# Image block with state-space scans, channel attention and windowed depthwise convolutions

A Trainium2 kernel in raw Bass, and a series of changes to it. Each change is traced through the code, then its result is given.

The kernel works through an image in phases; each phase opens its own semaphores, runs one stream per engine inside a `Block`, and closes with `end_phase`, which clears the semaphores and meets an all-engine barrier. `scan_layer` runs K = 4 directions over NCH = 8 chunks of T = 512 pixels, with the first and last chunk of each direction peeled and the six between them in a `Fori`; directions 2 and 3 walk the chunks downwards. `layer3_windows` runs once for each entry of `WINS`: Pool unfolds windows from `xc`, the sync engine moves them through a DRAM scratch into patches, and the tensor, scalar and vector engines convolve, gate and fold them back. For the overlapping windows (nw = 12, step 5, k = 9), `icnt` reuses the bytes of `xc` once `unfolded` has reached k, and the folded image is multiplied by it at the end. Within a phase only the explicit `wait_ge` calls order the engines and the DMAs.

## The inputs

The reference program's inputs, by name, type and shape:

~~~text
x: float32 [8, 192, 64, 64]
L0_conv_ln_g: float32 [192]
L0_conv_ln_b: float32 [192]
L0_conv_p1_w: float32 [192, 192]
L0_conv_p1_b: float32 [192]
L0_conv_p2in_w: float32 [192, 192]
L0_conv_p2in_b: float32 [192]
L0_conv_dw_w: float32 [192, 1, 3, 3]
L0_conv_dw_b: float32 [192]
L0_conv_x_proj_w: float32 [4, 44, 192]
L0_conv_dt_proj_w: float32 [4, 192, 12]
L0_conv_dt_proj_b: float32 [4, 192]
L0_conv_A_log: float32 [4, 192, 16]
L0_conv_Dp: float32 [4, 192]
L0_conv_on_g: float32 [192]
L0_conv_on_b: float32 [192]
L0_conv_ca_w1: float32 [12, 192]
L0_conv_ca_b1: float32 [12]
L0_conv_ca_w2: float32 [192, 12]
L0_conv_ca_b2: float32 [192]
L1_conv_norm_w: float32 [192]
L1_conv_norm_b: float32 [192]
L1_conv_w_in: float32 [384, 192]
L1_conv_ssm_in_w: float32 [384, 192]
L1_conv_x_proj_w: float32 [4, 28, 192]
L1_conv_dt_w: float32 [4, 192, 12]
L1_conv_dt_b: float32 [4, 192]
L1_conv_A_logs: float32 [768, 8]
L1_conv_Ds: float32 [768]
L1_conv_out_norm_w: float32 [192]
L1_conv_out_norm_b: float32 [192]
L1_conv_ssm_out_w: float32 [192, 192]
L1_conv_w_out: float32 [192, 192]
L2_conv_x_proj_weight: float32 [4, 38, 192]
L2_conv_dt_projs_weight: float32 [4, 192, 6]
L2_conv_dt_projs_bias: float32 [4, 192]
L2_conv_A_logs: float32 [768, 16]
L2_conv_Ds: float32 [768]
L2_conv_ln_g: float32 [1, 192, 1, 1]
L2_conv_ln_b: float32 [1, 192, 1, 1]
L3_conv_w1: float32 [64, 192]
L3_conv_b1: float32 [64]
L3_conv_w2: float32 [64, 64]
L3_conv_b2: float32 [64]
L3_conv_w3: float32 [192, 192]
L3_conv_b3: float32 [192]
L3_conv_wpos: float32 [64, 1, 3, 3]
L3_conv_bpos: float32 [64]
L3_conv_wse1: float32 [4, 64]
L3_conv_wse2: float32 [64, 4]
~~~

## The kernel

This version passes the check below. Parts that the changes do not touch are left out, as marked.

~~~python
from contextlib import ExitStack
from types import SimpleNamespace
import numpy as np
import concourse.bass as bass
from concourse import mybir
ALU = mybir.AluOpType
ACT = mybir.ActivationFunctionType
AX = mybir.AxisListType
F32 = mybir.dt.float32
BF16 = mybir.dt.bfloat16
NIMG, C, H, W = 8, 192, 64, 64
L = H * W
HC = C // 2
T = 512
NCH = L // T
ROWS = T // W
K = 4
NS = 16
CG = 128 // NS
NG = C // CG
NGH = NG // 2
NQ = C // 32
PADW = W + 2
EPS = 1e-5
SMALL = 0.00390625
CB = 64
WINS = ((4, 16, 16), (8, 8, 8), (12, 5, 9))
# ... lines 28 to 34 left out
PRE_W, PRE_N = columns([("p1", 2 * C), ("p2", 2 * C), ("g", 2), ("b", 2), ("p1b", 2), ("p2b", 2),
                        ("dw", 18), ("dwb", 2), ("D", 2 * K), ("mean", HC)])
SCAN_W, SCAN_N = columns([("wb", 2 * K * 128), ("wc", 2 * K * 128), ("dtb", 2 * K)])
RANK_N = 2 * K * C
# ... lines 39 to 44 left out
def semaphores(nc, stack, names):
    return SimpleNamespace(**{n: stack.enter_context(nc.semaphore(n)) for n in names.split()})
def end_phase(nc, sems):
    for s in vars(sems).values():
        nc.gpsimd.sem_clear(s)
    nc.all_engine_barrier()
class Carver:
    def __init__(self, arena):
        self.arena, self.at = arena, 0
# ... lines 54 to 58 left out
def halves(ap, n):
    return ap.rearrange("p (h t) -> p h t", h=2, t=n)
def chunk(ap3, i):
    return ap3[:, :, bass.ds(i * T, T)]
# ... lines 63 to 72 left out
LN_SEMS = "ln_mean ln_centered ln_square ln_var ln_std ln_rstd ln_normed ln_out"
# ... lines 74 to 101 left out
def layer0_before(nc, t, b):
# ... lines 103 to 112 left out
    with ExitStack() as stack:
        S = semaphores(nc, stack, LN_SEMS + " weights image cleared gate_conv branch_conv gate_done gate_stored "
                       "branch_padded taps_summed silu_done dsum_done init_done")
        with nc.Block() as block:
            @block.sync
            def _(sp):
                sp.dma_start(wt, t.pre_w).then_inc(S.weights, 16)
                sp.dma_start(x, t.x_in[b].rearrange("(h p) l -> p h l", h=2)).then_inc(S.image, 16)
                with sp.Fori(0, NCH) as i:
                    sp.wait_ge(S.gate_done, i + 1)
                    sp.dma_start(t.gate_scratch[:, :, bass.ds(i * T, T)], gate).then_inc(S.gate_stored, 16)
                sp.wait_ge(S.gate_stored, 16 * NCH)
            @block.gpsimd
            def _(pool):
                nc.gpsimd.memset(pad, 0.0).then_inc(S.cleared, 1)
            @block.tensor
            def _(pe):
                pe.wait_ge(S.weights, 16)
                pe.wait_ge(S.image, 16)
                with pe.Fori(0, NCH) as i:
                    pe.wait_ge(S.ln_rstd, i)
                    ln_pe(pe, S, i, ps, w["mean"], chunk(x, i), sq)
                    pe.wait_ge(S.ln_out, i + 1)
                    pe.wait_ge(S.gate_done, i)
                    conv192(pe, ps, (2, 3), p1, xn).then_inc(S.gate_conv, 1)
                    pe.wait_ge(S.branch_padded, i)
                    conv192(pe, ps, (4, 5), p2, xn).then_inc(S.branch_conv, 1)
            @block.scalar
            def _(act):
                act.wait_ge(S.cleared, 1)
                with act.Fori(0, NCH) as i:
                    act.wait_ge(S.branch_conv, i)
                    ln_act(act, S, i, ps, xc, sq, rstd, t.eps, w["b"], xn)
                    act.wait_ge(S.gate_conv, i + 1)
                    act.wait_ge(S.gate_stored, 16 * i)
                    for h in range(2):
                        m = act.activation(gate[:, h, :], ps[0:HC, 2 + h, :], ACT.Silu, bias=w["p1b"][:, h:h + 1])
                    m.then_inc(S.gate_done, 1)
                    act.wait_ge(S.branch_conv, i + 1)
                    for h in range(2):
                        m = act.activation(pad[:, h, bass.ds(i * ROWS + 1, ROWS), 1:W + 1],
                                           ps[0:HC, 4 + h, :].rearrange("p (y x) -> p y x", x=W),
                                           ACT.Identity, bias=w["p2b"][:, h:h + 1])
                    m.then_inc(S.branch_padded, 1)
                for h in range(2):
                    act.wait_ge(S.taps_summed, 9 * (h + 1))
                    act.activation(xs[:, h, :], xs[:, h, :], ACT.Silu, bias=w["dwb"][:, h:h + 1])\
                       .then_inc(S.silu_done, 1)
            @block.vector
            def _(v):
                v.wait_ge(S.weights, 16)
                v.wait_ge(S.image, 16)
                v.tensor_reduce(dsum, w["D"].rearrange("p (h k) -> p h k", h=2), AX.X, ALU.add).then_inc(S.dsum_done, 1)
                with v.Fori(0, NCH) as i:
                    v.wait_ge(S.ln_out, i)
                    ln_dve(v, S, i, ps, chunk(x, i), xc, rstd, w["g"])
                v.wait_ge(S.branch_padded, NCH)
                for h in range(2):
                    acc = xs[:, h, :].rearrange("p (y x) -> p y x", x=W)
                    for k in range(9):
                        tap = pad[:, h, k // 3:k // 3 + H, k % 3:k % 3 + W]
                        if k:
                            v.wait_ge(S.taps_summed, 9 * h + k)
                            v.scalar_tensor_tensor(acc, tap, taps[:, h, k:k + 1], acc, ALU.mult, ALU.add)\
                             .then_inc(S.taps_summed, 1)
                        else:
                            v.tensor_scalar(acc, tap, taps[:, h, 0:1], None, ALU.mult).then_inc(S.taps_summed, 1)
                v.wait_ge(S.dsum_done, 1)
                for h in range(2):
                    v.wait_ge(S.silu_done, h + 1)
                    v.tensor_scalar(x[:, h, :], xs[:, h, :], dsum[:, h:h + 1], None, ALU.mult).then_inc(S.init_done, 1)
        end_phase(nc, S)
def as_rows(ap2):
    return ap2.rearrange("p (y x) -> p y x", x=W)
def scan_layer(nc, t, rank, w_scan, w_rank, w_alog, cols):
    NSTEP = K * NCH
    cv = Carver(t.arena)
    wt = cv.take(HC, SCAN_N)
    wb, wc = (wt[:, slice(*SCAN_W[n])].rearrange("p (k h m) -> p k h m", k=K, h=2) for n in ("wb", "wc"))
    dtb = wt[:, slice(*SCAN_W["dtb"])].rearrange("p (h k) -> p h k", h=2)
    wz = cv.take(HC, 2 * K * C).rearrange("p (k h o) -> p k h o", k=K, h=2)
    neg_a = cv.take(128, K * NG)
    hs = cv.take(128, NG * T).rearrange("p (g t) -> p g t", g=NG)
    parts = cv.take(HC, 2 * 3 * 2 * T).rearrange("p (q r h t) -> p q r h t", q=2, r=3, h=2)
    stacks = cv.take(HC, 2 * NQ * T).rearrange("p (q n t) -> p q n t", q=2, n=NQ)
    u = cv.take(128, 2 * T).rearrange("p (n t) -> p n t", n=2)
    hc = cv.take(128, 3 * T).rearrange("p (n t) -> p n t", n=3)
    b_rep, c_rep = cv.take(128, T), cv.take(128, T)
    ranks = hs[0:rank, 0:6, :].rearrange("p g t -> p (g t)")[:, 0:RANK_N]
    ranks = ranks.rearrange("p (w k c) -> p w k c", w=2, k=K)
    xs, ys, ps = halves(t.xs[0:HC, :], L), halves(t.ys[0:HC, :], L), t.ps
    dt, dt1, dt2 = (parts[:, 0, r] for r in range(3))
    dx, dx1, dx2 = (parts[:, 1, r] for r in range(3))
    e_buf, log_buf, relu_buf, poly_buf = dx1, dt, dt2, dx2
    DBANK, XBANK, YBANK, PBANK = 0, 2, 4, 6
    LAG = 3
    def place(s):
        k, i = s // NCH, s % NCH
        return k, i if k < 2 else NCH - 1 - i
    def flip(ap, k):
        return ap if k < 2 else ap[:, ::-1]
    def px(ap2, k, i):
        lines = ap2.rearrange("p (y x) -> p x y", x=W) if cols[k] else as_rows(ap2)
        return lines[:, bass.ds(i * ROWS, ROWS), :]
    def shape(ap2):
        return as_rows(ap2)
    with ExitStack() as stack:
        S = semaphores(nc, stack, "weights a_exp a_ready wz_made wz_ready z_ready b_made c_made absz expz logz sqz reluz "
                       "poly big logs dt_made dx_made dt_r1 dx_r1 dt_r2 dx_r2 b_ready c_ready "
                       "dt_spread dx_spread decay u_made h_made hc_made summed y_added")
        stacked = [stack.enter_context(nc.semaphore(f"stacked{q}")) for q in range(NQ)]
        steps = []
        for k in range(K):
            steps += [(k, 0), (k, None), (k, NCH - 1)]
        def run(eng, body, warm, tail):
            warm()
            for k, i in steps:
                if i is None:
                    with eng.Fori(1, NCH - 1) as r:
                        if k < 2:
                            body(k, r, k * NCH + r, (k, r - 1), (k, r + 1))
                        else:
                            down = r * -1 + (NCH - 1)
                            body(k, down, k * NCH + r, (k, down + 1), (k, down - 1))
                else:
                    s = k * NCH + i
                    prev, nxt = place(s - 1) if s else None, place(s + 1) if s + 1 < NSTEP else None
                    body(*place(s), s, prev, nxt)
            tail()
        with nc.Block() as block:
            @block.sync
            def _(sp):
                sp.dma_start(wt, w_scan).then_inc(S.weights, 16)
                sp.dma_start(ranks, w_rank.rearrange("p (w k c) -> p w k c", w=2, k=K)).then_inc(S.weights, 16)
                sp.dma_start(neg_a, w_alog).then_inc(S.weights, 16)
                def stack_parts(s):
                    sp.wait_ge(S.dt_r2, s + 1)
                    sp.wait_ge(S.dx_r2, s + 1)
                    for q in range(NQ):
                        h, j = q // 3, q % 3
                        sp.wait_ge(S.dx_spread, s * NG + 4 * (q + 1) - NG)
                        for r in range(3):
                            sp.dma_start(stacks[32 * r:32 * r + 32, :, q, :],
                                         parts[32 * j:32 * j + 32, :, r, h, :]).then_inc(stacked[q], 16)
                def first_stacks():
                    sp.wait_ge(S.dt_r2, 1)
                    sp.wait_ge(S.dx_r2, 1)
                    for q in range(NQ):
                        h, j = q // 3, q % 3
                        for r in range(3):
                            sp.dma_start(stacks[32 * r:32 * r + 32, :, q, :],
                                         parts[32 * j:32 * j + 32, :, r, h, :]).then_inc(stacked[q], 16)
                run(sp, lambda k, i, s, prev, nxt: nxt and stack_parts(s + 1), first_stacks, lambda: None)
            @block.tensor
            def _(pe):
                pe.wait_ge(S.weights, 48)
                for k in range(K):
                    for h in range(2):
                        n = 2 * k + h
                        if n >= 4:
                            pe.wait_ge(S.wz_ready, n - 3)
                        pe.matmul(ps[0:HC, n % 4, 0:C], ranks[:, 0, k, h * HC:(h + 1) * HC], ranks[:, 1, k, :],
                                  start=True, stop=True).then_inc(S.wz_made, 1)
                pe.wait_ge(S.wz_ready, 2 * K)
                def prepare_z(k, i, s):
                    pe.wait_ge(S.b_ready, s)
                    pe.wait_ge(S.c_ready, s)
                    for o in range(2):
                        for h in range(2):
                            m = pe.matmul(shape(ps[0:HC, PBANK + o, :]), wz[:, k, h, o * HC:(o + 1) * HC],
# ... lines 283 to 304 left out
                def sum_states(s, g):
                    half, n = g // NGH, g % NGH
                    if n == 0:
                        pe.wait_ge(S.y_added, 2 * s + half - 1) if not (isinstance(s, int) and 2 * s + half < 2) else None
                    pe.wait_ge(S.hc_made, s * NG + g + 1)
                    off = (NGH - 1 - n) * CG
                    pe.matmul(ps[0:HC, YBANK + half, :], t.gather[:, off:off + HC], hc[:, g % 3, :],
                              start=n == 0, stop=n == NGH - 1).then_inc(S.summed, 1)
                def body(k, i, s, prev, nxt):
                    for g in range(NG):
                        spread(s, g)
                        if g >= LAG:
                            sum_states(s, g - LAG)
                        elif prev:
                            sum_states(s - 1, NG + g - LAG)
                        if nxt and g == 5:
                            prepare_z(*nxt, s + 1)
                        if nxt and g == 11:
                            prepare_bc(*nxt, s + 1)
                def warm():
                    prepare_z(*place(0), 0)
                    prepare_bc(*place(0), 0)
# ... lines 327 to 331 left out
            def _(act):
# ... lines 333 to 338 left out
                def softplus(k, s):
                    act.wait_ge(S.z_ready, s + 1)
                    if not isinstance(s, int) or s:
                        for q in range(NQ):
                            act.wait_ge(stacked[q], 48 * s)
# ... lines 344 to 354 left out
                def copy_b(s):
                    act.wait_ge(S.b_made, s + 1)
                    if not isinstance(s, int) or s:
                        act.wait_ge(S.u_made, s * NG)
                    act.activation(b_rep, ps[:, PBANK, :], ACT.Copy).then_inc(S.b_ready, 1)
                def copy_c(s):
                    act.wait_ge(S.c_made, s + 1)
                    if not isinstance(s, int) or s:
                        act.wait_ge(S.hc_made, s * NG)
                    act.activation(c_rep, ps[:, PBANK + 1, :], ACT.Copy).then_inc(S.c_ready, 1)
                def body(k, i, s, prev, nxt):
                    for g in range(NG):
                        if g == 1:
                            copy_c(s)
                        act.wait_ge(S.dt_spread, s * NG + g + 1)
                        bank = ps[:, DBANK + g % 2, :]
                        act.activation(bank, bank, ACT.Exp, scale=neg_a[:, k * NG + g:k * NG + g + 1])\
                           .then_inc(S.decay, 1)
                        if nxt and g == 7:
                            softplus(nxt[0], s + 1)
                    if nxt:
                        copy_b(s + 1)
                def warm():
                    softplus(0, 0)
                    copy_b(0)
                run(act, body, warm, lambda: None)
            @block.vector
            def _(v):
                v.wait_ge(S.a_exp, 1)
                v.tensor_scalar(neg_a, neg_a, -1.0, None, ALU.mult).then_inc(S.a_ready, 1)
                def make_u(s, g):
                    v.wait_ge(S.dx_spread, s * NG + g + 1)
# ... lines 387 to 389 left out
                def make_h(k, i, s, g):
                    v.wait_ge(S.decay, s * NG + g + 1)
                    v.wait_ge(S.u_made, s * NG + g + 1)
                    if not isinstance(s, int) or s:
                        v.wait_ge(S.hc_made, (s - 1) * NG + g + 1)
                        v.wait_ge(S.h_made, (s - 1) * NG + g + 1)
                    first = isinstance(s, int) and s % NCH == 0
                    last = T - 1 if k < 2 else 0
                    v.tensor_tensor_scan(flip(hs[:, g, :], k), flip(ps[:, DBANK + g % 2, :], k), flip(u[:, g % 2, :], k),
                                         0.0 if first else hs[:, g, last:last + 1], ALU.mult, ALU.add)\
                     .then_inc(S.h_made, 1)
                def logs(s):
# ... lines 402 to 411 left out
                def add_y(pk, pi, s, half):
                    v.wait_ge(S.summed, s * NG + NGH * (half + 1))
                    dst = px(ys[:, half, :], pk, pi)
                    v.tensor_tensor(dst, dst, shape(ps[0:HC, YBANK + half, :]), ALU.add).then_inc(S.y_added, 1)
                def body(k, i, s, prev, nxt):
                    make_u(s, 0)
                    for g in range(NG):
                        if g + 1 < NG:
                            make_u(s, g + 1)
                        make_h(k, i, s, g)
                        if prev and g == LAG + 1:
                            add_y(*prev, s - 1, 1)
                        if g == NGH + LAG + 1:
                            add_y(k, i, s, 0)
                        if nxt and g == 10:
                            logs(s + 1)
                        if nxt and g == 14:
                            split(s + 1, dt, dt1, dt2, S.dt_made, S.dt_r1, S.dt_r2)
                        if nxt and g == 17:
                            split(s + 1, dx, dx1, dx2, S.dx_made, S.dx_r1, S.dx_r2)
# ... lines 432 to 437 left out
            def _(pool):
                def combine(k, i, s):
                    pool.wait_ge(S.sqz, s + 1)
                    pool.tensor_tensor(poly_buf, e_buf, poly_buf, ALU.subtract).then_inc(S.poly, 1)
                    pool.wait_ge(S.logs, s + 1)
                    pool.wait_ge(S.reluz, s + 1)
                    pool.tensor_tensor(dt, dt, relu_buf, ALU.add).then_inc(S.dt_made, 1)
                    pool.wait_ge(S.dt_made, s + 1)
                    for h in range(2):
                        m = pool.tensor_tensor(shape(dx[:, h, :]), shape(dt[:, h, :]), px(xs[:, h, :], k, i), ALU.mult)
                    m.then_inc(S.dx_made, 1)
                def body(k, i, s, prev, nxt):
                    for g in range(NG):
                        if g == 0:
                            pool.wait_ge(S.c_ready, s + 1)
                        pool.wait_ge(S.h_made, s * NG + g + 1)
                        if not (isinstance(s, int) and s == 0 and g < 3):
                            pool.wait_ge(S.summed, s * NG + (g - 2))
                        pool.tensor_tensor(hc[:, g % 3, :], hs[:, g, :], c_rep, ALU.mult).then_inc(S.hc_made, 1)
                        if nxt and g == 9:
                            combine(*nxt, s + 1)
                run(pool, body, lambda: combine(*place(0), 0), lambda: None)
        for q in range(NQ):
            nc.gpsimd.sem_clear(stacked[q])
        end_phase(nc, S)
def layer0_after(nc, t, b):
# ... lines 464 to 473 left out
    with ExitStack() as stack:
        S = semaphores(nc, stack, LN_SEMS + " weights gate_loaded image gated mean_done hid_made hid_done att_made att_done added")
        with nc.Block() as block:
            @block.sync
            def _(sp):
                sp.dma_start(wt, t.l1_w).then_inc(S.weights, 16)
                sp.dma_start(ca2, t.ca2).then_inc(S.weights, 16)
                sp.dma_start(cab, t.cab).then_inc(S.weights, 16)
                sp.dma_start(xs, t.x_in[b].rearrange("(h p) l -> p h l", h=2)).then_inc(S.image, 16)
                with sp.Fori(0, NCH) as i:
                    sp.wait_ge(S.gated, i)
                    sp.dma_start(gate, t.gate_scratch[:, :, bass.ds(i * T, T)]).then_inc(S.gate_loaded, 16)
            @block.tensor
            def _(pe):
                pe.wait_ge(S.weights, 48)
                with pe.Fori(0, NCH) as i:
                    pe.wait_ge(S.ln_rstd, i)
                    ln_pe(pe, S, i, ps, w["mean"], chunk(ys, i), sq)
                pe.wait_ge(S.mean_done, 1)
                for h in range(2):
                    m = pe.matmul(ps[0:12, 2, 0:1], ca1[:, h, :], mean[:, h:h + 1], start=h == 0, stop=h == 1)
                m.then_inc(S.hid_made, 1)
                pe.wait_ge(S.hid_done, 1)
                for h in range(2):
                    m = pe.matmul(ps[0:HC, 3 + h, 0:1], ca2[:, h * HC:(h + 1) * HC], hid, start=True, stop=True)
                m.then_inc(S.att_made, 1)
            @block.scalar
            def _(act):
                act.wait_ge(S.weights, 48)
                with act.Fori(0, NCH) as i:
                    act.wait_ge(S.gated, i)
                    ln_act(act, S, i, ps, xc, sq, rstd, t.eps, w["l0b"], yn)
                act.wait_ge(S.hid_made, 1)
                act.activation(hid, ps[0:12, 2, 0:1], ACT.Relu, bias=cab[0:12, 2:3], scale=1.0 / L).then_inc(S.hid_done, 1)
                act.wait_ge(S.att_made, 1)
                for h in range(2):
                    act.activation(att[:, h:h + 1], ps[0:HC, 3 + h, 0:1], ACT.Sigmoid, bias=cab[:, h:h + 1])\
                       .then_inc(S.att_done, 1)
            @block.vector
            def _(v):
                v.wait_ge(S.weights, 48)
                with v.Fori(0, NCH) as i:
                    v.wait_ge(S.ln_out, i)
                    ln_dve(v, S, i, ps, chunk(ys, i), xc, rstd, w["l0g"])
                    v.wait_ge(S.ln_out, i + 1)
                    v.wait_ge(S.gate_loaded, 16 * (i + 1))
                    v.tensor_tensor(chunk(ys, i), yn, gate, ALU.mult).then_inc(S.gated, 1)
                v.wait_ge(S.gated, NCH)
                v.tensor_reduce(mean, ys, AX.X, ALU.add).then_inc(S.mean_done, 1)
                v.wait_ge(S.image, 16)
                for h in range(2):
                    v.wait_ge(S.att_done, h + 1)
                    v.scalar_tensor_tensor(xs[:, h, :], ys[:, h, :], att[:, h:h + 1], xs[:, h, :], ALU.mult, ALU.add)\
                     .then_inc(S.added, 1)
        end_phase(nc, S)
def layer1(nc, t):
# ... lines 530 to 545 left out
    with ExitStack() as stack:
        S = semaphores(nc, stack, LN_SEMS + " weights wu_made wu_ready u_made x2_made xss_done z_done sx2_done rows_made "
# ... lines 548 to 550 left out
        M = SimpleNamespace(**{"ln_" + n[2:]: s for n, s in vars(S).items() if n.startswith("m_")})
        with nc.Block() as block:
            @block.sync
            def _(sp):
                sp.dma_start(wt, t.l1_w).then_inc(S.weights, 16)
                sp.dma_start(dtw, t.l1_dtw.rearrange("p (k c) -> p k c", k=K)).then_inc(S.weights, 16)
                sp.dma_start(pick, t.pick.rearrange("p (k c) -> p k c", k=K)).then_inc(S.weights, 16)
                sp.dma_start(ddp, t.l2_d).then_inc(S.weights, 16)
            @block.tensor
            def _(pe):
# ... lines 561 to 567 left out
                with pe.Fori(0, NCH) as i:
# ... lines 569 to 585 left out
                    for bank, wm, rows in ((0, xb, K * DS1), (1, xcw, K * DS1), (2, xd, K * DTR1)):
                        for h in range(2):
                            m = pe.matmul(ps[0:rows, bank, :], wm[:, h, :], xss[:, h, :], start=h == 0, stop=h == 1)
                        if bank:
                            m.then_inc(S.rows_made if bank == 1 else S.dt_rows_made, 1)
                    pe.wait_ge(S.bc_done, i + 1)
                    pe.wait_ge(S.dt_copied, i + 1)
                    for k in range(K):
                        bank = 4 + 2 * (k % 2)
                        if k < 2:
                            pe.wait_ge(S.z_done if k == 0 else S.sx2_done, i + 1)
                        else:
                            pe.wait_ge(S.relu_done, K * i + k - 1)
                            pe.wait_ge(S.term_done, 2 * (K * i + k - 1))
# ... lines 600 to 646 left out
            def _(v):
# ... lines 648 to 652 left out
                with v.Fori(0, NCH) as i:
# ... lines 654 to 658 left out
                    for k in range(K):
# ... lines 660 to 662 left out
                        if k:
                            v.wait_ge(S.gain_done, (K - 1) * i + k - 1)
                            v.wait_ge(S.term_done, 2 * n)
                        out = term if k else gain
                        v.tensor_tensor(out, ez, rz, ALU.add).then_inc(S.dt_done, 1)
                        v.wait_ge(S.dt_done, n + 1)
# ... lines 669 to 689 left out
                for h in range(2):
                    v.tensor_scalar(ys[:, h, :], xs[:, h, :], dsum2[:, h:h + 1], None, ALU.mult).then_inc(S.init_done, 1)
        end_phase(nc, S)
def layer3_first(nc, t):
# ... lines 694 to 702 left out
    with ExitStack() as stack:
        S = semaphores(nc, stack, LN_SEMS + " weights conv_made conv_done")
        with nc.Block() as block:
            @block.sync
            def _(sp):
                sp.dma_start(wt, t.l3_w).then_inc(S.weights, 16)
                sp.dma_start(wt2, t.l3b_w).then_inc(S.weights, 16)
            @block.tensor
            def _(pe):
                pe.wait_ge(S.weights, 32)
                with pe.Fori(0, NCH) as i:
                    pe.wait_ge(S.ln_rstd, i)
                    ln_pe(pe, S, i, ps, w["mean"], chunk(ys, i), sq)
                    pe.wait_ge(S.ln_out, i + 1)
                    pe.wait_ge(S.conv_done, i)
                    for h in range(2):
                        m = pe.matmul(ps[:, 2, :], w1[:, h, :], ys[:, h, bass.ds(i * T, T)], start=h == 0, stop=h == 1)
                    m.then_inc(S.conv_made, 1)
            @block.scalar
            def _(act):
                act.wait_ge(S.weights, 32)
                with act.Fori(0, NCH) as i:
                    ln_act(act, S, i, ps, xc, sq, rstd, t.eps, w["b"], chunk(ys, i))
                    act.wait_ge(S.conv_made, i + 1)
                    act.activation(xc64[:, bass.ds(i * T, T)], ps[0:CB, 2, :], ACT.Identity, bias=b1)\
                       .then_inc(S.conv_done, 1)
            @block.vector
            def _(v):
                v.wait_ge(S.weights, 32)
                with v.Fori(0, NCH) as i:
                    v.wait_ge(S.ln_out, i)
                    ln_dve(v, S, i, ps, chunk(ys, i), xc, rstd, w["g"])
        end_phase(nc, S)
def layer3_windows(nc, t, n_win):
    nw, step, k = WINS[n_win]
    kk, nn = k * k, nw * nw
    P2 = nn // 2
    KP = k + 2
    LU, LP = P2 * kk, P2 * KP * KP
    cv = Carver(t.arena)
    xc = cv.take(CB, L)
    fold12 = cv.take(CB, L)
    at = cv.at
    unf = cv.take(CB, kk * nn).rearrange("p (a b m n) -> p a b m n", a=k, b=k, m=nw)
    cv.at = at
    pad = cv.take(128, LP)
    acc = cv.take(128, LP)
    cv.at = at + 17424
    uc = cv.take(128, LU)
    wt2 = cv.take(128, L3B_N)
    se2 = cv.take(8, 128)
    icnt = xc if nw == 12 else None
    ysum, hid, att = cv.take(128, P2), cv.take(8, P2), cv.take(128, P2)
    w = {n: wt2[:, a:e] for n, (a, e) in L3B_W.items()}
    out = (t.xs[0:CB, 0:L], t.xs[0:CB, L:2 * L], fold12)[n_win]
    pad4 = pad.rearrange("p (n y x) -> p n y x", n=P2, y=KP)
    acc4 = acc.rearrange("p (n y x) -> p n y x", n=P2, y=KP)
    uc4 = uc.rearrange("p (n y x) -> p n y x", n=P2, y=k)
    uc3 = uc.rearrange("p (n r) -> p n r", n=P2)
    ps = t.ps
    total = CB * kk * nn
    flat = t.fold_scratch[0:total]
    as_unf = flat.rearrange("(c j) -> c j", c=CB)
    as_patch = flat.rearrange("(a n c r) -> a c n r", a=2, c=CB, r=kk)
    flat2 = t.fold_scratch2[0:total]
    as_unf2 = flat2.rearrange("(c j) -> c j", c=CB)
    as_patch2 = flat2.rearrange("(a n c r) -> a c n r", a=2, c=CB, r=kk)
    unf2 = unf.rearrange("p a b m n -> p (a b m n)")
    spans = [(a, min(a + T, LU)) for a in range(0, LU, T)]
    def windows(a, lo, hi):
        im = as_rows(xc)
        e = lambda n: step * (nw - 1) + n + 1
        return im, e
    with ExitStack() as stack:
        S = semaphores(nc, stack, "weights counts unfolded stored patches cleared padded conv_made conv_done summed hid_made hid_done "
                       "att_made att_done scaled taps joined stored2 unf_loaded folded")
        with nc.Block() as block:
            @block.sync
            def _(sp):
                sp.dma_start(wt2, t.l3b_w).then_inc(S.weights, 16)
                sp.dma_start(se2, t.se2).then_inc(S.weights, 16)
                sp.wait_ge(S.unfolded, k)
                if icnt is not None:
                    sp.dma_start(icnt, t.inv_count).then_inc(S.counts, 16)
                sp.dma_start(as_unf, unf2).then_inc(S.stored, 16)
                sp.wait_ge(S.stored, 16)
                for a in range(2):
                    sp.dma_start(uc3[a * CB:(a + 1) * CB], as_patch[a]).then_inc(S.patches, 16)
                sp.wait_ge(S.joined, 1)
                for a in range(2):
                    sp.dma_start(as_patch2[a], uc3[a * CB:(a + 1) * CB]).then_inc(S.stored2, 16)
                sp.wait_ge(S.stored2, 32)
                sp.dma_start(unf2, as_unf2).then_inc(S.unf_loaded, 16)
                sp.wait_ge(S.unf_loaded, 16)
            @block.gpsimd
            def _(pool):
                for a in range(k):
                    src = as_rows(xc)[:, a:a + step * (nw - 1) + 1:step, :]
                    for c in range(k):
                        m = pool.tensor_copy(unf[:, a, c], src[:, :, c:c + step * (nw - 1) + 1:step])
                    m.then_inc(S.unfolded, 1)
                pool.wait_ge(S.stored, 16)
                pool.memset(pad, 0.0).then_inc(S.cleared, 1)
                pool.wait_ge(S.cleared, 1)
                pool.wait_ge(S.patches, 32)
                pool.tensor_copy(pad4[:, :, 1:k + 1, 1:k + 1], uc4).then_inc(S.padded, 1)
            @block.tensor
            def _(pe):
                pe.wait_ge(S.weights, 32)
                pe.wait_ge(S.patches, 32)
                for n, (a, e) in enumerate(spans):
                    if n >= 4:
                        pe.wait_ge(S.conv_done, n - 3)
                    pe.matmul(ps[:, n % 4, 0:e - a], w["w2"], uc[:, a:e], start=True, stop=True).then_inc(S.conv_made, 1)
                pe.wait_ge(S.summed, 1)
                pe.matmul(ps[0:8, 4, 0:P2], w["se1"], ysum, start=True, stop=True).then_inc(S.hid_made, 1)
                pe.wait_ge(S.hid_done, 1)
                pe.matmul(ps[:, 5, 0:P2], se2, hid, start=True, stop=True).then_inc(S.att_made, 1)
            @block.scalar
            def _(act):
                act.wait_ge(S.padded, 1)
                for n, (a, e) in enumerate(spans):
                    act.wait_ge(S.conv_made, n + 1)
                    act.activation(uc[:, a:e], ps[:, n % 4, 0:e - a], ACT.Identity, bias=w["b2"]).then_inc(S.conv_done, 1)
                act.wait_ge(S.hid_made, 1)
                act.activation(hid, ps[0:8, 4, 0:P2], ACT.Relu, scale=1.0 / kk).then_inc(S.hid_done, 1)
                act.wait_ge(S.att_made, 1)
                act.activation(att, ps[:, 5, 0:P2], ACT.Sigmoid).then_inc(S.att_done, 1)
            @block.vector
            def _(v):
                v.wait_ge(S.weights, 32)
                v.wait_ge(S.padded, 1)
                lo, n = KP + 1, LP - 2 * KP - 2
                for j in range(9):
                    off = lo + (j // 3 - 1) * KP + j % 3 - 1
                    src, dst, tap = pad[:, off:off + n], acc[:, lo:lo + n], w["dw"][:, j:j + 1]
                    if j == 0:
                        v.tensor_scalar(dst, src, tap, w["dwb"], ALU.mult, ALU.add).then_inc(S.taps, 1)
                    else:
                        v.wait_ge(S.taps, j)
                        v.scalar_tensor_tensor(dst, src, tap, dst, ALU.mult, ALU.add).then_inc(S.taps, 1)
                v.wait_ge(S.conv_done, len(spans))
                v.tensor_reduce(ysum, uc3, AX.X, ALU.add).then_inc(S.summed, 1)
                v.wait_ge(S.att_done, 1)
                v.tensor_tensor(uc3, uc3, att.unsqueeze(2).broadcast_to([128, P2, kk]), ALU.mult).then_inc(S.scaled, 1)
                v.wait_ge(S.scaled, 1)
                v.wait_ge(S.taps, 9)
                v.tensor_tensor(uc4, uc4, acc4[:, :, 1:k + 1, 1:k + 1], ALU.add).then_inc(S.joined, 1)
                v.wait_ge(S.unf_loaded, 16)
                img = as_rows(out)
                done = 0
                if step == k:
                    for a in range(k):
                        for c in range(k):
                            v.tensor_copy(img[:, a::k, c::k], unf[:, a, c]).then_inc(S.folded, 1)
                else:
                    v.memset(out, 0.0).then_inc(S.folded, 1)
                    done = 1
                    for a in range(k):
                        for c0, c1 in ((0, step), (step, k)):
                            dst = img[:, a:a + step * (nw - 1) + 1:step, c0 // step * step:]
                            x0 = c0 // step * step
                            rows = img[:, a:a + step * (nw - 1) + 1:step, x0:x0 + step * nw] if x0 + step * nw <= W else None
                            if rows is not None:
                                dst = rows.rearrange("p m (n c) -> p m n c", c=step)[:, :, :, 0:c1 - c0]
                                src = unf[:, a, c0:c1].rearrange("p c m n -> p m n c")
                                v.wait_ge(S.folded, done)
                                v.tensor_tensor(dst, dst, src, ALU.add).then_inc(S.folded, 1)
                                done += 1
                            else:
                                dst = img[:, a:a + step * (nw - 1) + 1:step, x0:x0 + step * (nw - 1)]
                                dst = dst.rearrange("p m (n c) -> p m n c", c=step)[:, :, :, 0:c1 - c0]
                                src = unf[:, a, c0:c1, :, 0:nw - 1].rearrange("p c m n -> p m n c")
                                v.wait_ge(S.folded, done)
                                v.tensor_tensor(dst, dst, src, ALU.add).then_inc(S.folded, 1)
                                x1 = x0 + step * (nw - 1)
                                dst = img[:, a:a + step * (nw - 1) + 1:step, x1:x1 + c1 - c0]
                                src = unf[:, a, c0:c1, :, nw - 1].rearrange("p c m -> p m c")
                                v.wait_ge(S.folded, done + 1)
                                v.tensor_tensor(dst, dst, src, ALU.add).then_inc(S.folded, 1)
                                done += 2
                    v.wait_ge(S.counts, 16)
                    v.wait_ge(S.folded, done)
                    v.tensor_tensor(out, out, icnt, ALU.mult).then_inc(S.folded, 1)
        end_phase(nc, S)
def layer3_last(nc, t, b):
    cv = Carver(t.arena)
    cv.take(CB, L)
    fold12 = cv.take(CB, L)
    wt, wt2 = cv.take(HC, L3_N), cv.take(128, L3B_N)
    w3x = wt[:, slice(*L3_W["w3x"])].rearrange("p (h o) -> p h o", h=2)
    b3 = wt[:, slice(*L3_W["b3"])]
    w3c = wt2[0:CB, slice(*L3B_W["w3c"])].rearrange("p (n o) -> p n o", n=3)
    res = cv.take(HC, 4 * T).rearrange("p (h n t) -> p h n t", h=2, n=2)
    ys, ps = halves(t.ys[0:HC, :], L), t.ps
    folds = (t.xs[0:CB, 0:L], t.xs[0:CB, L:2 * L], fold12)
    out = t.out[b].rearrange("(h p) l -> p h l", h=2)
    with ExitStack() as stack:
        S = semaphores(nc, stack, "weights made0 made1 biased0 biased1 stored0 stored1")
        made, biased, stored = (S.made0, S.made1), (S.biased0, S.biased1), (S.stored0, S.stored1)
        with nc.Block() as block:
            @block.sync
            def _(sp):
                sp.dma_start(wt, t.l3_w).then_inc(S.weights, 16)
                sp.dma_start(wt2, t.l3b_w).then_inc(S.weights, 16)
                with sp.Fori(0, NCH // 2) as i:
                    for n in range(2):
                        sp.wait_ge(biased[n], i + 1)
                        sp.dma_start(out[:, :, bass.ds((2 * i + n) * T, T)], res[:, :, n, :]).then_inc(stored[n], 16)
                for n in range(2):
                    sp.wait_ge(stored[n], 16 * (NCH // 2))
            @block.tensor
            def _(pe):
                pe.wait_ge(S.weights, 32)
                with pe.Fori(0, NCH // 2) as i:
                    for n in range(2):
                        at = bass.ds((2 * i + n) * T, T)
                        pe.wait_ge(biased[n], i)
                        for o in range(2):
                            bank = ps[0:HC, 2 * n + o, :]
                            cut = slice(o * HC, (o + 1) * HC)
                            for h in range(2):
                                pe.matmul(bank, w3x[:, h, cut], ys[:, h, at], start=h == 0, stop=False)
                            for f in range(3):
                                m = pe.matmul(bank, w3c[:, f, cut], folds[f][:, at], start=False, stop=f == 2)
                        m.then_inc(made[n], 1)
            @block.scalar
            def _(act):
                with act.Fori(0, NCH // 2) as i:
                    for n in range(2):
                        act.wait_ge(made[n], i + 1)
                        act.wait_ge(stored[n], 16 * i)
                        for o in range(2):
                            m = act.activation(res[:, o, n, :], ps[0:HC, 2 * n + o, :], ACT.Identity, bias=b3[:, o:o + 1])
                        m.then_inc(biased[n], 1)
        end_phase(nc, S)
def build(nc, d, out, phases=99):
    t = SimpleNamespace(**d)
    t.out = out
    with ExitStack() as stack:
        sb = lambda n, s, dt: stack.enter_context(nc.sbuf_tensor(n, s, dt))
# ... lines 944 to 948 left out
        t.ps = stack.enter_context(nc.psum_tensor("ps", [128, 8, T], F32))
        t.gate_scratch = nc.dram_tensor("gate_scratch", (HC, 2, L), F32).ap()
        t.fold_scratch = nc.dram_tensor("fold_scratch", (CB * 81 * 144,), F32).ap()
        t.fold_scratch2 = nc.dram_tensor("fold_scratch2", (CB * 81 * 144,), F32).ap()
        t.sel, t.gather = sel, gather
        t.eps = sb("eps", [128, 1], F32)
        S = semaphores(nc, stack, "constants eps_set")
        with nc.Block() as block:
            @block.gpsimd
            def _(pool):
                pool.memset(t.eps[:, :], EPS).then_inc(S.eps_set, 1)
            @block.sync
            def _(sp):
                sp.dma_start(sel[:, :, :], t.sel_c).then_inc(S.constants, 16)
                sp.dma_start(gather[:, :], t.gather_c).then_inc(S.constants, 16)
                sp.wait_ge(S.constants, 32)
# ... lines 965 to 974 left out
def by_half(w):
    w = np.asarray(w)
    return np.ascontiguousarray(w.reshape(2, HC, -1).transpose(1, 0, 2)).reshape(HC, -1)
def host_layouts(a):
# ... lines 979 to 992 left out
    for s, xp, dp, db, al, rank in (("s0", "L0_conv_x_proj_w", "L0_conv_dt_proj_w", "L0_conv_dt_proj_b", "L0_conv_A_log", 12),
# ... lines 994 to 997 left out
        for name, at in (("wb", rank), ("wc", rank + NS)):
            rows = np.tile(w[:, at:at + NS], (1, CG, 1))
            rep[name] = rows.reshape(K, 128, 2, HC).transpose(3, 0, 2, 1)
        put(s + "_w", SCAN_W, {**rep, "dtb": by_half(a[db].T)})
        d[s + "_r"] = np.stack([w[:, :rank].transpose(1, 0, 2), a[dp].transpose(2, 0, 1)], axis=1).reshape(rank, -1)
        al = a[al].reshape(K, NG, CG * NS)
        d[s + "_a"] = np.ascontiguousarray(al.transpose(2, 0, 1)).reshape(128, -1)
# ... lines 1005 to 1055 left out
    for m in range(nw):
        n[m * step:m * step + k] += 1.0
    d["inv_count"] = np.broadcast_to((1.0 / np.outer(n, n)).reshape(1, L), (CB, L)).astype(f)
    return {n: np.ascontiguousarray(v) for n, v in d.items()}
def kernel(**inputs):
# ... lines 1061 to 1064 left out
    aps = {n: nc.dram_tensor(n, v.shape, mybir.dt.from_np(v.dtype), kind="ExternalInput").ap()
           for n, v in arrays.items()}
    out = nc.dram_tensor("out", (NIMG, C, L), F32, kind="ExternalOutput").ap()
# ... lines 1068 to 1071 left out
~~~

## The check

Each version is built for the chip and then run in the instruction-level simulator with its race detector on. The run must end, and the outputs must be finite and agree with the reference within bounds. A version can fail by a data race (a PSUM bank conflict among them), a semaphore race, a deadlock, NaN or inf, wrong values, a read of memory that it has not written, or a refusal by the build. The simulator fills memory that was never written with NaN and refuses most reads of bytes that still belong to an earlier tile.

## Change 1, to the kernel above

~~~diff
--- before.py
+++ after.py
@@ -232,7 +232,7 @@
                         if k < 2:
                             body(k, r, k * NCH + r, (k, r - 1), (k, r + 1))
                         else:
-                            down = r * -1 + (NCH - 1)
+                            down = eng.snap(NCH - 1 - r)
                             body(k, down, k * NCH + r, (k, down + 1), (k, down - 1))
                 else:
                     s = k * NCH + i
@@ -774,7 +774,7 @@
         e = lambda n: step * (nw - 1) + n + 1
         return im, e
     with ExitStack() as stack:
-        S = semaphores(nc, stack, "weights counts unfolded stored patches cleared padded conv_made conv_done summed hid_made hid_done "
+        S = semaphores(nc, stack, "weights unfolded stored patches cleared padded conv_made conv_done summed hid_made hid_done "
                        "att_made att_done scaled taps joined stored2 unf_loaded folded")
         with nc.Block() as block:
             @block.sync
@@ -783,7 +783,7 @@
                 sp.dma_start(se2, t.se2).then_inc(S.weights, 16)
                 sp.wait_ge(S.unfolded, k)
                 if icnt is not None:
-                    sp.dma_start(icnt, t.inv_count).then_inc(S.counts, 16)
+                    sp.dma_start(icnt, t.inv_count).then_inc(S.weights, 16)
                 sp.dma_start(as_unf, unf2).then_inc(S.stored, 16)
                 sp.wait_ge(S.stored, 16)
                 for a in range(2):
@@ -830,7 +830,7 @@
                 act.activation(att, ps[:, 5, 0:P2], ACT.Sigmoid).then_inc(S.att_done, 1)
             @block.vector
             def _(v):
-                v.wait_ge(S.weights, 32)
+                v.wait_ge(S.weights, 48 if icnt is not None else 32)
                 v.wait_ge(S.padded, 1)
                 lo, n = KP + 1, LP - 2 * KP - 2
                 for j in range(9):
@@ -881,7 +881,6 @@
                                 v.wait_ge(S.folded, done + 1)
                                 v.tensor_tensor(dst, dst, src, ALU.add).then_inc(S.folded, 1)
                                 done += 2
-                    v.wait_ge(S.counts, 16)
                     v.wait_ge(S.folded, done)
                     v.tensor_tensor(out, out, icnt, ALU.mult).then_inc(S.folded, 1)
         end_phase(nc, S)
~~~

The change computes `down` through `eng.snap`, drops the `counts` semaphore, has the `icnt` load increment `weights`, and makes the vector engine wait for 48 on `weights` up front when `icnt` is loaded. Two things are to be checked: whether the snapped `down` names the same chunk on every reversed iteration, and whether `weights` at 32 on the tensor engine implies that `wt2` and `se2` have landed.

`eng.Fori(1, NCH - 1)` with `NCH = 8` gives r = 1 to 6. `NCH - 1 - r` then runs 6 down to 1, the same values as `r * -1 + (NCH - 1)`, and the snap stands inside the loop body, so it follows r. `place(s)` supplies the peeled ends 7 and 0. Every reversed iteration names its proper chunk.

For nw = 12 the sync engine issues `wt2`, `se2` and `icnt`, each adding 16 to `weights`. Only `sp.wait_ge(S.unfolded, k)` stands before the third, and Pool posts those 9 increments without any wait. Neither the first two loads' completion nor `pe.wait_ge(S.weights, 32)` is ordered before the third load's increment.

The Trainium skill, "DMA: Bandwidth & Descriptors", states that a transfer's 16 comes from engines that finish independently, and that transfers in flight on one semaphore fill each other's count. Fifteen from `wt2`, 16 from `se2` and one from `icnt` make 32 with part of `wt2` missing. The tensor engine's wait passes: a semaphore race.

Verdict: it fails with a semaphore race.

Result: the version failed with a semaphore race.

~~~text
SemaphoreRace: SP (I-17882) increments semaphore 123:weights from 32 to 48 and is not ordered after PE (I-17984)'s wait for it >= 32, which can be met by SP (I-17879) (incremented it to 16), SP (I-17880) (incremented it to 32) and also by SP (I-17880) (incremented it to 32) and this update: on hardware the wait may pass after either.
~~~

## Change 2, to the kernel above

~~~diff
--- before.py
+++ after.py
@@ -232,7 +232,7 @@
                         if k < 2:
                             body(k, r, k * NCH + r, (k, r - 1), (k, r + 1))
                         else:
-                            down = r * -1 + (NCH - 1)
+                            down = eng.snap(NCH - 1 - r)
                             body(k, down, k * NCH + r, (k, down + 1), (k, down - 1))
                 else:
                     s = k * NCH + i
@@ -783,7 +783,7 @@
                 sp.dma_start(se2, t.se2).then_inc(S.weights, 16)
                 sp.wait_ge(S.unfolded, k)
                 if icnt is not None:
-                    sp.dma_start(icnt, t.inv_count).then_inc(S.counts, 16)
+                    sp.dma_start(icnt, t.inv_count).then_inc(S.weights, 16)
                 sp.dma_start(as_unf, unf2).then_inc(S.stored, 16)
                 sp.wait_ge(S.stored, 16)
                 for a in range(2):
@@ -830,7 +830,7 @@
                 act.activation(att, ps[:, 5, 0:P2], ACT.Sigmoid).then_inc(S.att_done, 1)
             @block.vector
             def _(v):
-                v.wait_ge(S.weights, 32)
+                v.wait_ge(S.weights, 48 if icnt is not None else 32)
                 v.wait_ge(S.padded, 1)
                 lo, n = KP + 1, LP - 2 * KP - 2
                 for j in range(9):
@@ -881,7 +881,6 @@
                                 v.wait_ge(S.folded, done + 1)
                                 v.tensor_tensor(dst, dst, src, ALU.add).then_inc(S.folded, 1)
                                 done += 2
-                    v.wait_ge(S.counts, 16)
                     v.wait_ge(S.folded, done)
                     v.tensor_tensor(out, out, icnt, ALU.mult).then_inc(S.folded, 1)
         end_phase(nc, S)
~~~

The change snaps `down` in `run`, moves the `icnt` load's increment from `counts` to `weights`, raises the vector wait to 48 where `icnt` exists, and removes the `counts` wait while keeping its declaration. Two things are to be checked: whether `pe.wait_ge(S.weights, 32)` can pass only once `wt2` and `se2` are complete, and whether the vector wait for 48 is reachable without vector work.

`pe.wait_ge(S.weights, 32)` is the tensor engine's first instruction in `layer3_windows`, and its first matmuls read `w["w2"]`, a slice of `wt2`. With nw = 12 three sync-engine loads now add 16 each to `weights`: `wt2`, `se2`, `icnt`. The sync engine never waits on `weights`; before `icnt` it waits only for `unfolded` to reach k = 9, which Pool posts from copies of `xc` that need neither weights nor the tensor engine.

So all three loads can be in flight together. Each posts its 16 in pieces as separate DMA engines finish, and issue order on the queue does not order those completions. A count of 15 + 16 + 1 meets 32 while one engine's share of `wt2` is outstanding. The later `patches` wait counts other transfers. The wait for 32 has no single meaning, which is a semaphore race.

The vector wait for 48 needs the three loads and Pool's unfolding, and no vector instruction, so it is reachable. It also does not hold back the tensor engine's wait for 32 or its convolution matmuls.

Verdict: it fails with a semaphore race.

Result: the version failed with a semaphore race.

~~~text
SemaphoreRace: SP (I-17884) increments semaphore 177:weights from 32 to 48 and is not ordered after PE (I-17986)'s wait for it >= 32, which can be met by SP (I-17881) (incremented it to 16), SP (I-17882) (incremented it to 32) and also by SP (I-17882) (incremented it to 32) and this update: on hardware the wait may pass after either.
~~~

## Change 3, to the kernel above

~~~diff
--- before.py
+++ after.py
@@ -232,7 +232,7 @@
                         if k < 2:
                             body(k, r, k * NCH + r, (k, r - 1), (k, r + 1))
                         else:
-                            down = r * -1 + (NCH - 1)
+                            down = eng.snap(NCH - 1 - r)
                             body(k, down, k * NCH + r, (k, down + 1), (k, down - 1))
                 else:
                     s = k * NCH + i
@@ -774,7 +774,7 @@
         e = lambda n: step * (nw - 1) + n + 1
         return im, e
     with ExitStack() as stack:
-        S = semaphores(nc, stack, "weights counts unfolded stored patches cleared padded conv_made conv_done summed hid_made hid_done "
+        S = semaphores(nc, stack, "weights unfolded stored patches cleared padded conv_made conv_done summed hid_made hid_done "
                        "att_made att_done scaled taps joined stored2 unf_loaded folded")
         with nc.Block() as block:
             @block.sync
@@ -783,7 +783,7 @@
                 sp.dma_start(se2, t.se2).then_inc(S.weights, 16)
                 sp.wait_ge(S.unfolded, k)
                 if icnt is not None:
-                    sp.dma_start(icnt, t.inv_count).then_inc(S.counts, 16)
+                    sp.dma_start(icnt, t.inv_count).then_inc(S.weights, 16)
                 sp.dma_start(as_unf, unf2).then_inc(S.stored, 16)
                 sp.wait_ge(S.stored, 16)
                 for a in range(2):
@@ -881,7 +881,6 @@
                                 v.wait_ge(S.folded, done + 1)
                                 v.tensor_tensor(dst, dst, src, ALU.add).then_inc(S.folded, 1)
                                 done += 2
-                    v.wait_ge(S.counts, 16)
                     v.wait_ge(S.folded, done)
                     v.tensor_tensor(out, out, icnt, ALU.mult).then_inc(S.folded, 1)
         end_phase(nc, S)
~~~

The change snaps `down` in `run`, removes the `counts` semaphore and its wait, and has the `icnt` load increment `weights`, with the vector wait on `weights` left at 32. Two things are to be checked: whether the tensor engine's wait for 32 on `weights` covers both `wt2` and `se2`, and whether the final multiply by `icnt` is ordered after that load has landed.

The tensor engine waits for `weights` at 32 and then reads `w["w2"]` out of `wt2`. For nw = 12, `wt2`, `se2` and `icnt` together bring that semaphore to 48, and `icnt` is issued once Pool has posted `unfolded` 9 times, with no wait on `weights`. Thirty-two of those 48 steps need not be the first two loads'.

The vector engine opens with `v.wait_ge(S.weights, 32)` and then reads `w["dw"]` and `w["dwb"]`, also in `wt2`. Nothing orders the `icnt` increment after this wait. By the Trainium skill, "DMA: Bandwidth & Descriptors", early engine completions of one transfer can stand in for late ones of another on a shared semaphore: 15 + 16 + 1 = 32. This wait is a semaphore race as well.

The closing multiply by `icnt` has no vector wait for 48 ahead of it; `unf_loaded`, for which the vector engine waits, counts a later transfer on the same queue. The multiply stands at the end of the vector stream, behind the taps and the fold, so the race on the opening wait is met first.

Verdict: it fails with a semaphore race.

Result: the version failed with a semaphore race.

~~~text
SemaphoreRace: SP (I-17882) increments semaphore 123:weights from 32 to 48 and is not ordered after DVE (I-18043)'s wait for it >= 32, which can be met by SP (I-17879) (incremented it to 16), SP (I-17880) (incremented it to 32) and also by SP (I-17880) (incremented it to 32) and this update: on hardware the wait may pass after either.
~~~
